# A change to a kernel

A Trainium2 kernel in raw Bass. Each change is traced through the code before it is run; then its result is given, and at the end why.

## The inputs

From the reference program:

~~~python
kernel_name = 'mk_metaformer_d2_conv_nchw256_r4_5c0ffc'
~~~

The reference program's inputs, by name, type and shape:

~~~text
x: float32 [4, 64, 56, 56]
L0_conv_conv1_w: float32 [16, 64]
L0_conv_bn_gamma: float32 [16]
L0_conv_bn_beta: float32 [16]
L0_conv_bn_mean: float32 [16]
L0_conv_bn_var: float32 [16]
L0_conv_conv2_w: float32 [196, 16]
L0_conv_conv2_b: float32 [196]
L0_ffn_gate_w: float32 [64, 16]
L0_ffn_gate_b: float32 [16]
L0_ffn_w1: float32 [16, 64, 128]
L0_ffn_w2: float32 [16, 64, 128]
L0_ffn_w3: float32 [16, 128, 64]
L1_conv_S1s: float32 [48, 64, 3, 3]
L1_conv_S2s: float32 [6, 72, 64]
L1_conv_U1s: float32 [6, 8, 64]
L1_conv_U2s: float32 [432, 64, 3, 3]
L1_conv_bias: float32 [64]
L1_ffn_U_i: float32 [64, 64]
L1_ffn_V_i: float32 [64, 64]
L1_ffn_b_i: float32 [64]
L1_ffn_U_f: float32 [64, 64]
L1_ffn_V_f: float32 [64, 64]
L1_ffn_b_f: float32 [64]
L1_ffn_U_c: float32 [64, 64]
L1_ffn_V_c: float32 [64, 64]
L1_ffn_b_c: float32 [64]
L1_ffn_U_o: float32 [64, 64]
L1_ffn_V_o: float32 [64, 64]
L1_ffn_b_o: float32 [64]
~~~

## The kernel

This version passes the check below. Parts that the changes do not touch are left out, as marked.

~~~python
import concourse.bass as bass
from concourse import mybir
from collections import namedtuple
from contextlib import ExitStack
F32 = mybir.dt.float32
F16 = mybir.dt.float16
I32 = mybir.dt.int32
U32 = mybir.dt.uint32
ACT = mybir.ActivationFunctionType
ALU = mybir.AluOpType
AX = mybir.AxisListType
B, C, H, W = 4, 64, 56, 56
Q = B // 2
TOK = Q * W
K7, PAD7 = 7, 3
G, GC, CR = 4, 16, 16
E, HID = 16, 128
TERMS, RANK = 6, 8
LR = TERMS * RANK
LK = 108
NK = TERMS * RANK * 9 // LK
HALF = W // 2
LN_C_EPS, LN_T_EPS, BN_EPS = 1e-6, 1e-5, 1e-5
GSCALE, WSCALE, XSCALE = 0.5, 64.0, 2.0 ** -3
O_MAX = 1.0 - 2.0 ** -24
HSCALE = 2.0 ** -14
GRID = 1.5 * 2.0 ** 13
CMHALF, CONE, CZERO, CHALF = range(4)
LEAD = 4
LAG = 6
XN_ROWS = PAD7 + H + LEAD
N3_TOP = 5
N3_ROWS = N3_TOP + H + 3
X_ROWS = H + LEAD + 1
FIRST = LEAD + 4
EG = 2
NG = E // EG
NT = K7
Places = namedtuple("Places", """MEAN MEAN_ORDER XC SQ VAR VE RSB RSC CONV1 RELU RED H1 SI H2 DB VV DBS HD W3 TAPA PA TAPD PROD CONV
LOGIT LG MAX IDX NM TANH PW GAT IXF DM DT DP DPLO DUPX X4 DUP XS OUT3 OUT2 PRE0 COPY RSE""")
def main_places():
    s = [12 + 5 * k for k in range(NG)]
    return Places(
        MEAN=(0, 1), MEAN_ORDER=(0, 1), XC=(1, 2), SQ=3, VAR=(4, 5), VE=6, RSB=(10, 11), RSC=12,
        CONV1=2, RELU=(4, 5), RED=7,
        H1=s, SI=[t + 1 for t in s], H2=[t + 1 for t in s], DB=[t + 2 for t in s], VV=[(t + 2, t + 3) for t in s],
        DBS=[t + 4 for t in s[:-1]] + [s[-1] + 3], HD=[],
        W3=[(t + 8, t + 9) for t in s[:-1]] + [(s[-1] + 5, s[-1] + 6)],
        TAPA=[t + 3 for t in s[:NT]], PA=[], TAPD=[(t + 4, t + 5) for t in s[:NT]], PROD=[(t + 4, t + 5) for t in s[:NT]],
        CONV=[2, 6, 7, 14, 19, 24, 29, 34, 39],
        LOGIT=16, LG=18, MAX=23, IDX=28, NM=24, TANH=27, PW=29,
        GAT=0, IXF=3, DM=((4, 5), (6, 8)), DT=(8, 9), DP=10, DPLO=11, DUPX=44, X4=47, DUP=54, XS=55, OUT3=54, OUT2=53,
        PRE0={51: (0, 1, 2), 52: (3, 4), 53: (5, 6), 54: (7, 8)}, COPY=None, RSE=None)
def head_places():
    s = [12 + 5 * k for k in range(NG)]
    return Places(
        MEAN=(2, 6), MEAN_ORDER=(1, 0), XC=(4, 7), SQ=8, VAR=(15, 15), VE=16, RSB=(27, 27), RSC=28,
        CONV1=0, RELU=(1, 1), RED=2,
        H1=[3] + [t + 2 for t in s[:-1]], SI=[4] + [t + 3 for t in s[:-1]], H2=[7] + [t + 3 for t in s[:-1]],
        DB=s, VV=[(t + 1, t + 1) for t in s], DBS=[], HD=[t + 3 for t in s],
        W3=[(t + 5, t + 5) for t in s],
        TAPA=[5] + [t + 4 for t in s[:NT - 1]], PA=[6] + s[1:NT], TAPD=[(t + 1, t + 1) for t in s[:NT]],
        PROD=[(t + 2, t + 2) for t in s[:NT]],
        CONV=[13, 15, 20, 25, 30, 35, 42, 45, 48],
        LOGIT=41, LG=46, MAX=47, IDX=49, NM=48, TANH=50, PW=51,
        GAT=0, IXF=0, DM=((0, 0), (0, 0)), DT=(1, 1), DP=2, DPLO=3, DUPX=50, X4=51, DUP=53, XS=54, OUT3=54, OUT2=54,
        PRE0={55: tuple(range(9))}, COPY=5, RSE=23)
OUT_FREE_AT = (13, 48)
PRODUCTS = 3 + 2 * 3
PRE1_AT = {3: (0, 1, 2, 3, 4), 6: (5, 6, 7, 8)}
SLOT = (2, 0, 1)
MAIN, HEAD = main_places(), head_places()
COMPOSE_AT = ({19: 4, 24: 4, 29: 4, 34: 4, 39: 4, 44: 4}, {14: 4, 19: 4, 24: 4, 29: 4, 34: 4, 39: 1})
SEL_AT, WMHI_AT, W3S_AT, RECHI_AT, RECNEG_AT = (29, 30), (29, 30), 31, 33, 52
CONST_AT, IDUP_AT, SELZ_AT = 30, 35, 40
WMLO_AT, RECLO_AT, WC_AT = (33, 38, 43, 48), (14, 19, 24, 29, 34, 39), (45, 51)
def build_program(nc, x, conv1_w, bn_gamma, bn_beta, bn_mean, bn_var, conv2_w, conv2_b, gate_w, gate_b,
                  w1, w2, w3, S1s, S2s, U1s, U2s, conv_bias, U_i, V_i, b_i, U_c, V_c, b_c, U_o, V_o, b_o, out):
    with ExitStack() as ctx:
        def sb(name, shape, dt=F32):
            return ctx.enter_context(nc.sbuf_tensor(name, shape, dt))
        def pb(name):
            return ctx.enter_context(nc.psum_tensor(name, [128, 512], F32))
        def sem(name):
            return ctx.enter_context(nc.semaphore(name))
        X = sb("X", [128, X_ROWS, Q, W])
        XN = sb("XN", [128, XN_ROWS, Q, W + 2 * PAD7])
        N3 = sb("N3", [128, N3_ROWS, Q, W + 2])
        SL = sb("SL", [128, 4, Q, W])
        XC = sb("XC", [128, 4, Q, W])
        SQ = sb("SQ", [128, 4, Q, W])
        VE = sb("VE", [TOK, 4, 2])
        RS_Y = sb("RS_Y", [TOK, 4, 2])
        RSE = sb("RSE", [TOK, 4, 2, C])
        RSB = sb("RSB", [128, 4, Q, W])
        CST = sb("CST", [128, 4])
# ... lines 97 to 108 left out
        REP = sb("REP", [33, 128])
        W2T = sb("W2T", [33, G * K7 * K7])
        BNV = sb("BNV", [CR, 4])
        BNT = sb("BNT", [CR, 4])
        BNS = sb("BNS", [CR, 2])
        BN = sb("BN", [96, 2])
        PM3 = sb("PM3", [96, 3, 2])
        PM = sb("PM", [128, 2])
        MHI = sb("MHI", [128, 1])
        MLO = sb("MLO", [128, 1])
# ... lines 119 to 122 left out
        WT = sb("WT", [128, K7 * K7, 2, G, GC], F16)
        RED = sb("RED", [128, TOK], F16)
        ACC = sb("ACC", [128, 4 * TOK])
        PD = sb("PD", [128, 4 * TOK])
        PA = sb("PA", [128, 3 * TOK])
        STG = sb("STG", [128, 2, E, HID])
        WM = sb("WM", [128, 2, 2, E, HID], F16)
        W3 = sb("W3", [128, E, C])
        GW = sb("GW", [128, 2, E])
        GB = sb("GB", [1, 2, E])
        GBB = sb("GBB", [TOK, 2, E])
        SEL = sb("SEL", [128, 2, E, HID], F16)
        DP = sb("DP", [128, TOK], F16)
        DH = sb("DH", [2 * E, TOK], F16)
        XS = sb("XS", [128, 2 * TOK], F16)
        LG = sb("LG", [TOK, 2, E])
        MX = sb("MX", [TOK, 2, 8])
        NMX = sb("NMX", [TOK, 2])
        IX = sb("IX", [TOK, 2, 8], U32)
        IXF = sb("IXF", [TOK, 2, 8])
        PT = sb("PT", [TOK, 2])
        PW = sb("PW", [TOK, 2, 2])
        DM = sb("DM", [TOK, 2, 2, E])
        IOTI = sb("IOTI", [TOK, E], I32)
        IOT = sb("IOT", [TOK, E])
        SI = sb("SI", [128, EG * 2 * TOK])
        VV = sb("VV", [128, EG * 2 * TOK])
        DBS = sb("DBS", [128, EG * 2 * TOK])
        HD = sb("HD", [128, 2, EG, 2, TOK])
# ... lines 152 to 155 left out
        WC = sb("WC", [128, 9, 128])
        CB = sb("CB", [128, 1])
        UF = sb("UF", [128, 3, C])
        UH = sb("UH", [128, 3, C], F16)
        UL = sb("UL", [128, 3, C], F16)
        UX = sb("UX", [128, 2, 3, 2, C], F16)
        BF = sb("BF", [33, 3, C])
        BH = sb("BH", [33, 3, C], F16)
        BX = sb("BX", [128, 3, 2, C], F16)
        ONEH = sb("ONEH", [128, TOK], F16)
        VF = sb("VF", [128, 3, C])
        VH = sb("VH", [128, 3, C], F16)
        VW = sb("VW", [128, 3, 2, C], F16)
        VB = sb("VB", [128, 3, 2, C], F16)
        ONE = sb("ONE", [1, TOK])
        HIST = sb("HIST", [128, W, B])
        G6 = sb("G6", [128, B, 6])
        O5 = sb("O5", [128, B, 5])
        HR = sb("HR", [128, B], F16)
        H5 = sb("H5", [128, B, 5], F16)
        OUT = sb("OUT", [128, Q, W])
        ID = sb("ID", [128, 128])
        IDUP = sb("IDUP", [128, 2, 2, 128], F16)
        MEAN = sb("MEAN", [128, 128])
        MEAN2 = sb("MEAN2", [128, 2])
        GATES = [pb(f"GATES{k}") for k in range(2)]
        CT = pb("CT")
        TAPB = pb("TAPB")
        H1B = pb("H1B")
        H2B = pb("H2B")
        DB = pb("DB")
        YB = pb("YB")
        ADD3 = CT[:, 0:12].rearrange("z (b k) -> z b k", k=3)
        CELL = CT[:, 16:28].rearrange("z (b k) -> z b k", k=3)
        TC5 = CT[:, 32:52].rearrange("z (b k) -> z b k", k=5)
        gates = [g[:, 0:HALF * B * 3].rearrange("z (k b t) -> z t b k", b=B, k=3) for g in GATES]
        REDF = TAPB[64:96, TOK:2 * TOK]
        YE, YC = YB[:, 0:TOK], YB[:, TOK:2 * TOK]
        LOGITS = YB[0:TOK, 2 * TOK:2 * TOK + 2 * E]
        DT = TAPB[0:2 * E, 0:TOK]
        X4D = GATES[0][:, 0:2 * TOK]
        def means(lstm):
            return ((H1B, H2B) if lstm else GATES)
        def variance(lstm):
            return H2B[0:TOK, 0:8] if lstm else CT[0:TOK, 128:136]
        def spread(lstm):
            return DB if lstm else GATES[1]
        def logits(lstm):
            return LOGITS if lstm else CT[0:TOK, 144:144 + 2 * E]
        def last_taps(lstm, k):
            return TAPB if lstm or k == 0 else GATES[0]
        def dispatch(lstm):
            return DT if lstm else YB[0:2 * E, 256:256 + TOK]
        def sems(names):
            return [sem(n) for n in names.split()]
        (ld_x, ld_rest, ld_w, ld_u, ld_row, ld_inv, ld_exp, set_pool, set_act, set_dve, set_pe, setup_step, mean_set, rep_set, bns_set, w2m_set, wt_set, wc_set, h_set,
         rec_hi, rec_lo, rec_set, w3_set, wm_hi, wm_lo, lead_mean, lead_xc, lead_sq, lead_var, lead_ve, lead_rs, lead_rsb, lead_rsc, lead_xn) = sems(
            "ld_x ld_rest ld_w ld_u ld_row ld_inv ld_exp set_pool set_act set_dve set_pe setup_step mean_set rep_set bns_set w2m_set wt_set wc_set h_set "
            "rec_hi rec_lo rec_set w3_set wm_hi wm_lo lead_mean lead_xc lead_sq lead_var lead_ve lead_rs lead_rsb lead_rsc lead_xn")
        (mean_done, xc_done, sq_done, var_done, ve_done, rs_step, rsb_done, rsc_done, xn_done, xn4_done, xd_step, cp_ready, cp_step) = \
            norm_sems = sems(
            "mean_done xc_done sq_done var_done ve_done rs_step rsb_done rsc_done xn_done xn4_done xd_step cp_ready cp_step")
        (conv1_done, relu_done, redlo_done, tapa_done, cpa_done, pa_done, tapd_done, prod_done, acc_step, slot1_done) = inv_sems = sems(
            "conv1_done relu_done redlo_done tapa_done cpa_done pa_done tapd_done prod_done acc_step slot1_done")
        (logit_done, gat_ready, gat_step, nm_done, tanh_done, pw_done, ixf_done, dm_done, dT_done, dp_step, dup_done,
# ... lines 221 to 232 left out
        E_SKIP, C_SKIP = 2, 4
# ... lines 234 to 237 left out
        N_X = 2 * Q
# ... lines 239 to 242 left out
        def col(v):
            return v.rearrange("(a b) -> a b", b=1)
        def row(v):
            return v.rearrange("(a b) -> a b", a=1)
        halves = [slice(64 * p, 64 * p + 64) for p in range(2)]
        REC_SCALES = ((slice(0, 1), GSCALE), (slice(1, 3), 0.5 * GSCALE))
        def x_loads(a, b):
            return [(X[64 * p:64 * p + 64, a:b, q, :], x_dram[p, :, q, a:b, :]) for p in range(2) for q in range(Q)]
# ... lines 251 to 268 left out
        def _(sp):
            sp.wait_ge(set_pool, 4)
            for dst, src in inv_loads[2:]:
                sp.dma_start(dst, src).then_inc(ld_inv, 16)
            for n, c in enumerate(counted):
                sp.sem_inc(c, 16 if c is ostored else 1 + left_out.get(c, 0))
                if n == len(counted) // 2:
                    for dst, src in inv_loads[:2]:
                        sp.dma_start(dst, src).then_inc(ld_inv, 16)
            for dst, src in row_loads:
                sp.dma_start(dst, src).then_inc(ld_row, 16)
            for dst, src in u_loads:
                sp.dma_start(dst, src).then_inc(ld_u, 16)
            for dst, src in exp_loads:
                sp.dma_start(dst, src).then_inc(ld_exp, 16)
            for dst, src in w_loads:
                sp.dma_start(dst, src).then_inc(ld_w, 16)
            for dst, src in x_loads(FIRST, H):
                sp.dma_start(dst, src).then_inc(ld_rest, 16)
            with sp.Fori(0, H) as r:
                sp.wait_ge(oadd_done, 1 + 2 * r + 2)
                for p in range(2):
                    sp.dma_start(out_v[p, :, r, :, :], OUT[64 * p:64 * p + 64, :, :]).then_inc(ostored, 16)
            sp.wait_ge(ostored, 16 + 32 * H)
        def rows(engine, a, b):
            return nc.Fori(a, b, engines=bass.OrderedEngineSet([engine.engine]), hint_back_edge=True,
                           head_slot={engine.engine: 0})
        def const(k, like):
            shape = list(like.shape)
            c = CST[0:shape[0], k:k + 1]
            for _ in range(len(shape) - 2):
                c = c.unsqueeze(1)
            return c.broadcast_to(shape)
        def window(row_j, i, j0, n):
            a = XN[:, row_j + i, :, j0:j0 + W]
            return bass.AP(a.tensor, a.offset, [a.ap[0], [1, n], a.ap[1], a.ap[2]])
        RSN = 3
        CPN = 4
        XDN = 4
        ACN = 2 * NT + 1
        GAT = 3
        def rsqrt_spread(pool, done, base):
            pool.tensor_tensor(RS_Y[:, :, :], VE[:, :, :], const(CMHALF, VE[:, :, :]), ALU.pow).then_inc(done, 1)
            pool.wait_ge(done, base + 1)
            for k in range(2):
                pool.tensor_tensor(RSE[:, 2 * k:2 * k + 2], RS_Y[:, 2 * k:2 * k + 2].unsqueeze(3).broadcast_to([TOK, 2, 2, C]),
                                   const(CONE, RSE[:, 2 * k:2 * k + 2]), ALU.mult).then_inc(done, 1)
        def out_half(pool, j, half):
            r = j - LAG
            ws = slice(half * HALF, (half + 1) * HALF)
            pool.wait_ge(h_done, 1 + r * W + (half + 1) * HALF)
            pool.wait_ge(ostored, 16 + 32 * r)
            for p in range(2):
                h = HIST[64 * p:64 * p + 64, ws, :].rearrange("z w (q p) -> z p q w", p=2)[:, p]
                pool.tensor_tensor(OUT[64 * p:64 * p + 64, :, ws], h,
                                   CST[64 * p:64 * p + 64, CHALF:CHALF + 1].unsqueeze(1).broadcast_to([64, Q, HALF]),
                                   ALU.mult).then_inc(ocopy_done, 1)
            pool.wait_ge(ocopy_done, 1 + 4 * r + 2 * half + 2)
            pool.tensor_tensor(OUT[:, :, ws], OUT[:, :, ws], RES4[:, :, ws], ALU.add).then_inc(oadd_done, 1)
        def acc(k):
            return 2 * k - 1 if k else 0
        def accumulate(pool, j, k):
            a = 1 + ACN * j + acc(k)
            pool.wait_ge(pa_done, 1 + NT * j + k + 1)
            if k == 0:
                pool.wait_ge(prod_done, 1 + 2 * NT * j + 2)
            else:
                pool.wait_ge(acc_step, a)
            pool.tensor_tensor(ACC[:, 0:3 * TOK], ACC[:, 0:3 * TOK], PA[:, :], ALU.add).then_inc(acc_step, 1)
            if k:
                pool.wait_ge(prod_done, 1 + 2 * NT * j + 2 * k + 2)
                pool.wait_ge(acc_step, a + 1)
                pool.tensor_tensor(ACC[:, :], ACC[:, :], PD[:, :], ALU.add).then_inc(acc_step, 1)
        def slot1(pool, j):
            n = 1 + ACN * j + 2 * NT - 1
            pool.wait_ge(acc_step, n)
            pool.tensor_tensor(ACC[:, 0:2 * TOK], ACC[:, 0:2 * TOK], ACC[:, 2 * TOK:4 * TOK], ALU.add).then_inc(acc_step, 1)
            pool.wait_ge(acc_step, n + 1)
            pool.tensor_tensor(ACC[:, 0:TOK], ACC[:, 0:TOK], ACC[:, TOK:2 * TOK], ALU.add).then_inc(acc_step, 1)
            pool.wait_ge(acc_step, n + 2)
            pool.wait_ge(cp_step, 1 + CPN * j + 4)
            pool.tensor_tensor(SL[:, 1], ACC[:, 0:TOK].rearrange("z (q w) -> z q w", q=Q), X[:, j, :, :],
                               ALU.add).then_inc(slot1_done, 1)
        def pool_head_row(pool, j):
# ... lines 353 to 368 left out
            pool.tensor_tensor(XN2[:, :].rearrange("z (q w) -> z q w", q=Q), XC[:, 1], RSB[:, 1], ALU.mult).then_inc(xn_done, 1)
            if pre:
                pool.tensor_tensor(XN4[:, :].rearrange("z (q w) -> z q w", q=Q), XC[:, 3], RSB[:, 3], ALU.mult).then_inc(xn4_done, 1)
            else:
                pool.sem_inc(xn4_done, 1)
            accumulate(pool, j, 4)
            digits = ((XD2, XN2), (XD4, XN4)) if pre else ((XD2, XN2),)
            for k, (xd, xn) in enumerate(digits):
                pool.tensor_tensor(xd[:, 0].rearrange("z (q w) -> z q w", q=Q), XC[:, 2 * k + 1], RSB[:, 2 * k + 1],
                                   ALU.mult).then_inc(xd_step, 1)
            if not pre:
                pool.sem_inc(xd_step, 1)
            accumulate(pool, j, 5)
# ... lines 382 to 384 left out
            for xd, xn in digits:
                pool.tensor_tensor(xd[:, 1], xn[:, :], xd[:, 0], ALU.subtract).then_inc(xd_step, 1)
            if not pre:
                pool.sem_inc(xd_step, 1)
            accumulate(pool, j, 6)
            slot1(pool, j)
        def pool_row(pool, j, involution):
# ... lines 392 to 426 left out
            for xd, xn in ((XD2, XN2), (XD4, XN4)):
                pool.tensor_tensor(xd[:, 1], xn[:, :], xd[:, 0], ALU.subtract).then_inc(xd_step, 1)
            a = 1 + ACN * j
            for k in range(NG):
# ... lines 431 to 457 left out
            else:
                pool.wait_ge(cp_step, 1 + CPN * j + 4)
                pool.tensor_tensor(SL[:, 1], CST[:, CZERO:CZERO + 1].unsqueeze(1).broadcast_to([128, Q, W]),
                                   CST[:, CZERO:CZERO + 1].unsqueeze(1).broadcast_to([128, Q, W]), ALU.mult).then_inc(slot1_done, 1)
            pool.wait_ge(slot1_done, 1 + j + 1)
            out_half(pool, j, 1)
        @block.gpsimd
        def _(pool):
            pool.memset(W1C[:, :, :, :], 0.0).then_inc(set_pool, 1)
            pool.memset(W2T[:, :], 0.0).then_inc(set_pool, 1)
            pool.memset(BF[:, :, :], 0.0)
            pool.memset(GW[:, :, :], 0.0).then_inc(set_pool, 1)
            for k, v in ((CMHALF, -0.5), (CONE, 1.0), (CZERO, 0.0), (CHALF, 0.5)):
                last = pool.memset(CST[:, k:k + 1], v)
            last.then_inc(set_pool, 1)
            pool.memset(ID[:, :], 0.0).then_inc(set_pool, 1)
            pool.wait_ge(set_pool, 5)
            pool.affine_select(out=ID[:, :], in_=ID[:, :], compare_op=ALU.not_equal, fill=1.0, base=0,
                               pattern=[[-1, 128]], channel_multiplier=1).then_inc(set_pool, 1)
            pool.memset(PM3[:, :, :], 1.0).then_inc(set_pool, 1)
            pool.wait_ge(set_pool, 7)
            pool.affine_select(out=PM3[:, :, :], in_=PM3[:, :, :], compare_op=ALU.is_ge, fill=0.0, base=0,
                               pattern=[[-32, 3], [-CR, 2]], channel_multiplier=1).then_inc(set_pool, 1)
            pool.wait_ge(set_pool, 8)
            pool.affine_select(out=PM3[:, :, :], in_=PM3[:, :, :], compare_op=ALU.is_ge, fill=0.0, base=CR - 1,
                               pattern=[[32, 3], [CR, 2]], channel_multiplier=-1).then_inc(set_pool, 1)
            pool.iota(IOTI[:, :], pattern=[[1, E]], base=0, channel_multiplier=0).then_inc(set_pool, 1)
            pool.memset(SL[:, :, :, :], 0.0).then_inc(set_pool, 1)
            pool.memset(X[:, H:X_ROWS], 0.0).then_inc(set_pool, 1)
            pool.memset(IX[:, :, :], 0)
            pool.memset(PW[:, :, :], 0.0)
            for r in (RES2A, RES2, RES3A, RES3):
                last = pool.memset(r[:, :, :], 0.0)
            last.then_inc(set_pool, 1)
            for w in (0, W + 1):
                pool.memset(N3[:, :, :, w:w + 1], 0.0)
            pool.wait_ge(ld_x, 16 * N_X)
            pool.wait_ge(set_pool, 13)
            pool.tensor_copy(SL[:, 0], X[:, LEAD, :, :]).then_inc(lead_xn, 1)
            pool.wait_ge(ld_inv, 16 * len(inv_loads))
            pool.tensor_scalar(BNT[:, 0:1], BNV[:, 3:4], BN_EPS, None, ALU.add).then_inc(set_pool, 1)
            pool.memset(BNT[:, 1:2], -0.5).then_inc(set_pool, 1)
            pool.wait_ge(set_pool, 15)
            pool.tensor_tensor(BNT[:, 2:3], BNT[:, 0:1], BNT[:, 1:2], ALU.pow).then_inc(set_pool, 1)
            pool.wait_ge(lead_ve, 1)
            rsqrt_spread(pool, lead_rs, 0)
            pool.wait_ge(lead_rsc, 2)
            pool.wait_ge(set_dve, 1)
            for i in range(LEAD):
                pool.tensor_tensor(XN[:, i + PAD7, :, PAD7:PAD7 + W], XC[:, i], RSB[:, i], ALU.mult).then_inc(lead_xn, 1)
            for j in range(LAG):
                if j == 2:
                    pool.wait_ge(ld_rest, 16 * N_X)
                pool_head_row(pool, j)
            with rows(pool, LAG, H) as j:
                pool_row(pool, j, True)
            with rows(pool, H, H + LAG) as j:
                pool_row(pool, j, False)
        def act_fill(act, j, t, involution, lstm, experts, pre):
            P = MAIN if lstm else HEAD
# ... lines 518 to 526 left out
            if t == P.COPY:
# ... lines 528 to 531 left out
                for dst, src in ((RES2, RES2A), (RES3, RES3A)):
                    act.activation(dst[:, :, :], src[:, :, :], ACT.Copy).then_inc(cp_step, 1)
                act.wait_ge(cp_step, 1 + CPN * j + 2)
                act.activation(RES4A[:, :, :], SL[:, 3], ACT.Copy).then_inc(res4a_done, 1)
                act.activation(RES2A[:, :, :], SL[:, 1], ACT.Copy).then_inc(cp_step, 1)
                act.activation(RES3A[:, :, :], SL[:, 2], ACT.Copy).then_inc(cp_step, 1)
            if t == P.RSE:
                act.wait_ge(rs_step, 1 + RSN * j + 1)
                for k in range(2):
                    act.activation(RSE[:, 2 * k:2 * k + 2], RS_Y[:, 2 * k:2 * k + 2].unsqueeze(3).broadcast_to([TOK, 2, 2, C]),
                                   ACT.Copy).then_inc(rs_step, 1)
            if t == P.RSC:
                act.wait_ge(rsb_done, 1 + j + 1)
# ... lines 545 to 547 left out
            if involution:
# ... lines 549 to 556 left out
                if lstm and t in P.TAPA:
                    k = P.TAPA.index(t)
                    act.wait_ge(tapa_done, 1 + NT * j + k + 1)
                    act.wait_ge(acc_step, 1 + ACN * j + (acc(k - 1) + 1 if k else 0))
                    act.activation(PA[:, :], TAPB[:, 0:3 * TOK], ACT.Copy).then_inc(cpa_done, 1)
            if t == P.NM:
                act.wait_ge(gat_step, 1 + GAT * j + 2)
                act.activation(NMX[:, :], MX[:, :, 1], ACT.Copy, scale=-0.5).then_inc(nm_done, 1)
            if t == P.TANH:
                act.wait_ge(nm_done, 1 + j + 1)
                for p in range(2):
                    act.activation(PT[:, p:p + 1], MX[:, p, 0:1], ACT.Tanh, scale=0.5, bias=NMX[:, p:p + 1]).then_inc(tanh_done, 1)
            if t == P.PW:
                act.wait_ge(tanh_done, 1 + 2 * j + 2)
                act.wait_ge(dm_done, 1 + 2 * j + 2)
                for m, v in ((0, 0.5), (1, -0.5)):
                    act.activation(PW[:, :, m], PT[:, :], ACT.Copy, scale=v, bias=0.5).then_inc(pw_done, 1)
            if t == P.DP:
                act.wait_ge(dT_done, 1 + j + 1)
                for dst in (DP, DH):
                    act.activation(dst[0:2 * E, :], dispatch(lstm), ACT.Copy).then_inc(dp_step, 1)
            if t == P.XS:
                act.wait_ge(dup_done, 1 + j + 1)
                act.activation(XS[:, :], H1B[:, 0:2 * TOK], ACT.Copy).then_inc(xs_done, 1)
            if pre and t == P.X4:
                act.wait_ge(dupx_done, 1 + j + 1)
                act.activation(X4S[:, :], X4D[:, :], ACT.Copy, scale=XSCALE).then_inc(x4_done, 1)
            if experts and t in P.SI:
                k = P.SI.index(t)
                act.wait_ge(h1_done, 1 + NG * j + k + 1)
                act.wait_ge(v_done, 1 + 2 * NG * j + 2 * k)
                act.activation(SI[:, :], H1B[:, 0:EG * 2 * TOK], ACT.Silu, scale=1 / WSCALE).then_inc(si_done, 1)
            if experts and lstm and t in P.DBS:
                k = P.DBS.index(t)
                act.wait_ge(db_done, 1 + NG * j + k + 1)
                act.wait_ge(hd_done, 1 + NG * j + k)
                act.activation(DBS[:, :], DB[:, 0:EG * 2 * TOK], ACT.Copy).then_inc(dbs_done, 1)
        def act_registers(act, j, t, involution):
            P = MAIN
# ... lines 596 to 619 left out
            if t in P.DBS:
                k = P.DBS.index(t)
                act.to_reg(1 + NG * j + k + 1)
                act.to_reg(1 + NG * j + k)
        def act_row(act, j, involution, lstm, experts, pre):
            for t in range(W):
                if lstm:
                    n = (j - LAG) * W + t
                    c, w = divmod(t, HALF)
                    act.wait_ge(gates_done, 1 + n + 1)
                    act.activation(G6[:, :, 2:5], gates[c][:, w, :, :], ACT.Tanh, scale=1 / GSCALE).then_inc(step_in, 1)
                    act_registers(act, j, t, involution)
                    act.wait_ge(step_in, 1 + 2 * n + 2)
# ... lines 633 to 638 left out
        def act_head_row(act, j):
            for t in range(W):
                act_fill(act, j, t, True, False, j >= E_SKIP, j >= C_SKIP)
                if j == 0:
                    for k, a in enumerate((0, 32)):
                        if t == SEL_AT[k]:
                            act.activation(SEL[a:a + 2 * E, :, :, :].rearrange("z p e n -> z (p e) n"),
                                           ID[a:a + 2 * E, a:a + 2 * E].unsqueeze(2).broadcast_to([2 * E, 2 * E, HID]),
                                           ACT.Copy).then_inc(set_act, 1)
                for k in range(2):
                    if j == 1 and t == WMHI_AT[k]:
                        act.wait_ge(ld_exp, 16 * len(exp_loads))
                        act.activation(WM[:, k, 0], STG[:, k], ACT.Copy, scale=WSCALE).then_inc(wm_hi, 1)
                if j == 1 and t == W3S_AT:
                    act.activation(W3[:, :, :], W3[:, :, :], ACT.Copy, scale=1.0 / WSCALE).then_inc(w3_set, 1)
                if j == 2 and t == RECHI_AT:
                    act.wait_ge(ld_w, 16 * len(w_loads))
                    for g, a in REC_SCALES:
                        n = g.stop - g.start
                        act.activation(BH[:, g, :], BF[:, g, :], ACT.Copy, scale=a).then_inc(rec_hi, 1)
                        act.activation(UX[:, 0, g, :, :], UF[:, g, :].unsqueeze(2).broadcast_to([128, n, 2, C]), ACT.Copy,
                                       scale=a / XSCALE).then_inc(rec_hi, 1)
                        act.activation(VH[64:128, g, :], VF[64:128, g, :], ACT.Copy, scale=0.5 / HSCALE * a).then_inc(rec_hi, 1)
                        act.activation(VW[0:64, g, :, :], VF[0:64, g, :].unsqueeze(2).broadcast_to([64, n, 2, C]), ACT.Copy,
                                       scale=0.5 / HSCALE * a).then_inc(rec_hi, 1)
                    act.wait_ge(rec_hi, 8)
                    act.activation(BX[0:1, :, :, :], BH[0:1, :, :].unsqueeze(2).broadcast_to([1, 3, 2, C]), ACT.Copy)\
                        .then_inc(rec_set, 1)
                if j == 3 and t == RECNEG_AT:
                    act.wait_ge(rec_lo, 6)
                    act.activation(VB[:, :, :, :], VW[:, :, :, :], ACT.Copy, scale=HSCALE).then_inc(rec_set, 1)
        @block.scalar
        def _(act):
            for dst, src in x_loads(0, FIRST):
                act.dma_start(dst, src).then_inc(ld_x, 16)
            act.wait_ge(set_pool, 4)
            act.activation(PT[:, 0:1], CST[0:TOK, CZERO:CZERO + 1], ACT.Copy)
            act.wait_ge(lead_xc, 1)
            act.activation(SQ[:, :, :, :], XC[:, :, :, :], ACT.Square).then_inc(lead_sq, 1)
            act.wait_ge(lead_var, 1)
            act.activation(VE[:, :, :], H2B[0:TOK, 0:8].rearrange("z (s p) -> z s p", s=4), ACT.Copy, bias=LN_C_EPS)\
                .then_inc(lead_ve, 1)
            act.wait_ge(w2m_set, 1)
            for g in range(1, G):
                last = act.activation(WT[:, :, 1, g, :], W2M[:, 1, g, :].unsqueeze(2).broadcast_to([128, K7 * K7, GC]), ACT.Copy)
            last.then_inc(wt_set, 1)
            act.wait_ge(lead_rsb, 1)
            act.activation(RSB[:, :, :, :].rearrange("z s q w -> z (s q w)"), DB[:, 0:4 * TOK], ACT.Copy).then_inc(lead_rsc, 2)
            act.wait_ge(set_dve, 3)
            for j in range(LAG):
                act_head_row(act, j)
            with rows(act, LAG, H) as j:
                act_row(act, j, True, True, True, True)
            with rows(act, H, H + LAG) as j:
                act_row(act, j, False, True, True, True)
        def dve_fill(dve, j, t, involution, lstm, experts, pre):
            P = MAIN if lstm else HEAD
            for n, k in enumerate(P.MEAN_ORDER):
                if t == P.XC[n]:
                    s = slice(2 * k, 2 * k + 2)
                    dve.wait_ge(mean_done, 1 + 2 * j + n + 1)
                    dve.tensor_tensor(XC[:, s].rearrange("z s q w -> z (s q w)"), SL[:, s].rearrange("z s q w -> z (s q w)"),
                                      means(lstm)[k][:, 0:2 * TOK], ALU.subtract).then_inc(xc_done, 1)
            if involution and t == P.RED:
                dve.wait_ge(relu_done, 1 + 2 * j + 2)
# ... lines 704 to 744 left out
            if t == P.DPLO:
                dve.wait_ge(dp_step, 1 + 3 * j + 2)
                dve.tensor_tensor(DP[32:64, :], dispatch(lstm), DH[:, :], ALU.subtract).then_inc(dp_step, 1)
            if lstm and t == OUT_FREE_AT[0]:
                dve.wait_ge(ocopy_done, 1 + 4 * (j - LAG))
# ... lines 750 to 800 left out
        def fill_registers(dve, j, t, involution, lstm, experts):
            P = MAIN if lstm else HEAD
            if not lstm:
                return
            if t < W - 1:
                n = (j - LAG) * W + t + 1
                dve.to_reg(1 + n + 1)
                dve.to_reg(1 + 2 * n + 2)
            if t == P.GAT:
                dve.to_reg(1 + 2 * j)
                dve.to_reg(1 + j)
                dve.to_reg(1 + GAT * j)
            for n, k in enumerate(P.MEAN_ORDER):
                if t == P.XC[n]:
                    dve.to_reg(1 + 2 * j + n + 1)
            if t == P.DM[0][0] or t == P.LG:
                dve.to_reg(1 + j + 1)
            if t == P.RED:
                dve.to_reg(1 + 2 * j + 2)
            if t == P.DPLO:
                dve.to_reg(1 + 3 * j + 2)
            if t == OUT_FREE_AT[0]:
                dve.to_reg(1 + 4 * (j - LAG))
            if t == OUT_FREE_AT[1]:
                dve.to_reg(1 + 4 * (j - LAG) + 2)
            if t == P.OUT2 or t == P.OUT3:
                dve.to_reg(1 + NG * (j + 1))
            if t == P.MAX:
                dve.to_reg(1 + GAT * j + 1)
                dve.to_reg(1 + 2 * j)
            if t == P.IDX:
                dve.to_reg(1 + GAT * j + 2)
            for k in range(NG):
                if experts and t == P.VV[k][0]:
                    dve.to_reg(1 + NG * j + k + 1)
                if involution and k < NT and t in P.PROD[k]:
                    h = P.PROD[k].index(t)
                    dve.to_reg(1 + 2 * NT * j + 2 * k + h + 1)
                    dve.lower_ap(window(j, k, 2 * h, 2))
        def h_times_c(dve, t):
            dve.scalar_tensor_tensor(out=ADD3[:, :, 2], in0=HIST[:, t, :], scalar=0.5, in1=CELL[:, :, 2],
                                     op0=ALU.mult, op1=ALU.mult).then_inc(step_in, 1)
        def dve_row(dve, j, first, before, involution, lstm, experts, pre):
            for t in range(W):
                if lstm:
                    n = (j - LAG) * W + t
                    if t == 0:
                        dve.wait_ge(h_done, before)
                        h_times_c(dve, W - 1)
                    dve.wait_ge(step_in, first if t == 0 else 1 + 2 * n + 2)
                    dve.tensor_tensor_scan(CELL.rearrange("z b k -> z (b k)"), G6[:, :, :].rearrange("z b k -> z (b k)")[:, 0::2],
                                           ADD3.rearrange("z b k -> z (b k)"), 0.0, op0=ALU.mult, op1=ALU.add)\
                        .then_inc(cell_done, 1)
                    fill_registers(dve, j, t, involution, lstm, experts)
                    if t == W - 1:
                        dve.reg_add(first, first, 2 * W)
                        dve.reg_add(before, before, W)
                    dve.wait_ge(o1_done, 1 + n + 1)
                    dve.reciprocal(O5[:, :, 3], O5[:, :, 1]).then_inc(rec_done, 1)
                    dve.wait_ge(t_done, 1 + n + 1)
                    dve.scalar_tensor_tensor(out=HR[:, :], in0=O5[:, :, 1], scalar=HSCALE, in1=TC5[:, :, 0], op0=ALU.mult, op1=ALU.mult)\
                        .then_inc(hd1_done, 1)
                    dve.wait_ge(rec_done, 1 + n + 1)
                    dve.tensor_tensor_scan(H5[:, :, :].rearrange("z b k -> z (b k)"), O5[:, :, :].rearrange("z b k -> z (b k)"),
                                           TC5.rearrange("z b k -> z (b k)"), 0.0, op0=ALU.mult, op1=ALU.add)\
                        .then_inc(hd2_done, 1)
                    dve.tensor_tensor(HIST[:, t, :], O5[:, :, 1], TC5[:, :, 0], ALU.mult).then_inc(h_done, 1)
                    if t < W - 1:
                        dve.wait_ge(h_done, 1 + n + 1)
                        h_times_c(dve, t)
                dve_fill(dve, j, t, involution, lstm, experts, pre)
        steps = [0]
        def link(dve, ins):
            steps[0] += 1
            ins.then_inc(setup_step, 1)
            dve.wait_ge(setup_step, steps[0])
        def dve_head_row(dve, j):
            for t in range(W):
# ... lines 879 to 892 left out
                for n in range(4):
                    if j == 1 and t == WMLO_AT[n]:
                        k, half = divmod(n, 2)
                        e = slice(half * E // 2, (half + 1) * E // 2)
                        dve.wait_ge(wm_hi, k + 1)
                        dve.scalar_tensor_tensor(out=WM[:, k, 1, e], in0=STG[:, k, e], scalar=WSCALE, in1=WM[:, k, 0, e],
                                                 op0=ALU.mult, op1=ALU.subtract).then_inc(wm_lo, 1)
                if j == 3 and t in RECLO_AT:
                    n, part = divmod(RECLO_AT.index(t), 3)
                    g, a = REC_SCALES[n]
                    dve.wait_ge(rec_hi, 8)
                    for m in range(2):
                        if part == 0:
                            last = dve.scalar_tensor_tensor(out=UX[:, 1, g, m, :], in0=UF[:, g, :], scalar=a / XSCALE,
                                                            in1=UX[:, 0, g, m, :], op0=ALU.mult, op1=ALU.subtract)
                        elif part == 1:
                            last = dve.scalar_tensor_tensor(out=BX[32:33, g, m, :], in0=BF[32:33, g, :], scalar=a,
                                                            in1=BH[32:33, g, :], op0=ALU.mult, op1=ALU.subtract)
                        else:
                            last = dve.scalar_tensor_tensor(out=VW[64:128, g, m, :], in0=VF[64:128, g, :], scalar=0.5 / HSCALE * a,
                                                            in1=VH[64:128, g, :], op0=ALU.mult, op1=ALU.subtract)
                    last.then_inc(rec_lo, 1)
                if j == 1 and t in WC_AT:
                    h = halves[WC_AT.index(t)]
                    dve.wait_ge(wc_set, 1)
                    dve.tensor_scalar(WC[h, 0:8, h], DB[0:64, 0:8 * C].rearrange("z (k c) -> z k c", k=8),
                                      1.0 / (2 * TERMS), None, ALU.mult)
                    dve.tensor_scalar(WC[h, 8, h], H2B[0:64, 0:C], 1.0 / (2 * TERMS), None, ALU.mult).then_inc(h_set, 1)
        @block.vector
        def _(dve):
# ... lines 923 to 931 left out
            dve.memset(XN[:, PAD7:, :, PAD7 + W:], 0.0).then_inc(set_dve, 1)
            dve.wait_ge(lead_mean, 1)
            dve.tensor_tensor(XC[:, :, :, :], X[:, 0:LEAD], H1B[:, 0:4 * TOK].rearrange("z (s q w) -> z s q w", s=4, q=Q),
                              ALU.subtract).then_inc(lead_xc, 1)
            for tile_, v in ((REP, 0.0), (PM, 1.0), (MHI, 0.0), (MLO, 0.0), (RED, 1.0), (ONE, 1.0), (DP, 0.0), (XS, 0.0)):
                link(dve, dve.memset(tile_[:], v))
# ... lines 938 to 950 left out
            link(dve, dve.tensor_tensor(BNT[:, 3:4], BNS[:, 0:1], BNV[:, 2:3], ALU.mult))
            dve.tensor_tensor(BNS[:, 1:2], BNV[:, 1:2], BNT[:, 3:4], ALU.subtract).then_inc(bns_set, 1)
            dve.wait_ge(set_pe, 1)
            link(dve, dve.tensor_copy(W2HI[:, :], YB[:, 0:G * K7 * K7]))
# ... lines 955 to 983 left out
        def prefill(pe, c, k):
            if k < 3:
                return pe.matmul(GATES[c][:, SLOT[k] * TOK:(SLOT[k] + 1) * TOK], BX[:, k].rearrange("z m c -> z (m c)"),
                                 ONEH[:, :], start=(k == 0), stop=False, skip_group_check=True)
            d, g = divmod(k - 3, 3)
            xs = X4S[:, :].rearrange("z (p q w) -> z p q w", p=2, q=Q)[:, :, :, c * HALF:(c + 1) * HALF]
            return pe.matmul(GATES[c][:, SLOT[g] * TOK:(SLOT[g] + 1) * TOK].rearrange("z (q p t) -> z p q t", q=Q, p=2),
                             UX[:, d, g].rearrange("z m c -> z (m c)"), xs, start=False, stop=False, skip_group_check=True)
        def variances(pe, bank, a, b):
            for k in range(a, b):
                last = pe.matmul(bank[:, 2 * k:2 * k + 2], SQ[:, k].rearrange("z q w -> z (q w)"), MEAN2[:, :],
                                 start=True, stop=True, skip_group_check=True)
            return last
        def spread_rs(pe, bank, a, b):
            for k in range(a, b):
                last = pe.matmul(bank[:, k * TOK:(k + 1) * TOK], RSE[:, k].rearrange("z p c -> z (p c)"),
                                 ID[0:TOK, 0:TOK], start=True, stop=True, skip_group_check=True)
            return last
        def taps(pe, bank, i, j0, a, b):
            for m in range(a, b):
                last = pe.matmul(bank[:, m * TOK:(m + 1) * TOK], WT[:, i * K7 + j0 + m].rearrange("z p g c -> z (p g c)"),
                                 RED[:, :], start=(m == 0), stop=True, skip_group_check=True)
            return last
        def expert_in(pe, bank, which, k):
            for m in range(EG):
                for part in range(2):
                    last = pe.matmul(bank[:, m * 2 * TOK:(m + 1) * 2 * TOK], WM[:, which, part, EG * k + m, :], XS[:, :],
                                     start=(m == 0 and part == 0), stop=(part == 1), skip_group_check=True)
            return last
        def expert_out(pe, k, m, first):
            for p in range(2):
                last = pe.matmul(YE[64 * p:64 * p + 64, :], W3[:, EG * k + m, :], HD[:, k % 2, m, p, :],
                                 start=first, stop=(k == NG - 1 and m == EG - 1), skip_group_check=True)
            return last
        def duplicate(pe, bank, xd):
            for p in range(2):
                for d in range(2):
                    last = pe.matmul(bank[:, p * TOK:(p + 1) * TOK], IDUP[:, d, p, :], xd[:, d, :],
                                     start=(p == 0 and d == 0), stop=(d == 1), skip_group_check=True)
            return last
        def pe_fill(pe, j, t, involution, lstm, experts, pre):
            P = MAIN if lstm else HEAD
# ... lines 1026 to 1185 left out
        def multiply_loaded(pe, out, weights, moving):
            return pe.add_instruction(mybir.InstMatmult(
                name=nc.get_next_instruction_name(), engine=mybir.EngineType.PE, start_tensor_calc=False, stop_tensor_calc=True,
                ldweights=False, tile_size=(128, 128), tile_position=(0, 0), bass_skip_group_check=True,
                ins=[pe.lower_ap(moving), pe.lower_ap(weights)], outs=[pe.lower_ap(out)]))
        def pe_registers(pe, j, t, involution):
            P = MAIN
# ... lines 1193 to 1237 left out
            if t == P.DUPX or t == P.DUP:
                pe.to_reg(1 + 4 * j + 4)
        def pe_row(pe, j, involution, lstm, experts, pre):
            for t in range(W):
                if lstm:
# ... lines 1243 to 1255 left out
        def compose(pe, a, b):
            for n in range(a, b):
                k, m = divmod(n, NK + 1)
                bank, c = (DB, C * k) if k < 8 else (H2B, 0)
                if m == 0:
                    last = pe.matmul(bank[0:64, c:c + C], S1[:, :, k], U1[:, :], start=True, stop=False, skip_group_check=True)
                else:
                    last = pe.matmul(bank[0:64, c:c + C], U2[:, m - 1, :, k], S2[:, m - 1, :], start=False, stop=(m == NK),
                                     skip_group_check=True)
            return last
        def pe_head_row(pe, j):
            n = sum(COMPOSE_AT[0].values()) if j else 0
            if j == E_SKIP:
                pe.wait_ge(wm_lo, 4)
                pe.wait_ge(w3_set, 1)
                pe.wait_ge(set_act, 3)
                pe.wait_ge(h_set, 2)
            if j == C_SKIP:
                pe.wait_ge(rec_set, 2)
            for t in range(W):
                if j == 0 and t == HEAD.DUP:
                    pe.wait_ge(set_dve, 4)
                pe_fill(pe, j, t, True, False, j >= E_SKIP, j >= C_SKIP)
                if j < 2 and t in COMPOSE_AT[j]:
                    if n == 0:
# ... lines 1281 to 1286 left out
        def _(pe):
            pe.wait_ge(mean_set, 1)
            pe.wait_ge(ld_x, 16 * N_X)
            pe.matmul(H1B[:, 0:4 * TOK], MEAN[:, :], X[:, 0:LEAD].rearrange("z s q w -> z (s q w)"), start=True, stop=True)\
                .then_inc(lead_mean, 1)
            pe.wait_ge(lead_sq, 1)
            variances(pe, variance(True), 0, LEAD).then_inc(lead_var, 1)
            pe.wait_ge(rep_set, 1)
            pe.wait_ge(ld_inv, 16 * len(inv_loads))
            pe.matmul(YB[:, 0:G * K7 * K7], REP[:, :], W2T[:, :], start=True, stop=True, skip_group_check=True).then_inc(set_pe, 1)
            pe.wait_ge(set_pool, 6)
            pe.wait_ge(lead_rs, RSN)
            spread_rs(pe, spread(True), 0, LEAD).then_inc(lead_rsb, 1)
            pe.wait_ge(bns_set, 1)
            pe.matmul(TAPB[0:96, 256:258], REP[0:CR, 0:96], BNS[:, :], start=True, stop=True, skip_group_check=True)
            pe.wait_ge(ld_row, 16 * len(row_loads))
            pe.matmul(TAPB[0:TOK, 300:300 + 2 * E], ONE[0:1, 0:TOK], GB[0:1, :, :].rearrange("z p e -> z (p e)"), start=True,
                      stop=True, skip_group_check=True).then_inc(set_pe, 1)
            pe.wait_ge(set_dve, 3)
            pe.wait_ge(lead_xc, 1)
            pe.wait_ge(lead_xn, 1 + LEAD)
            pe.wait_ge(wt_set, 1)
            for j in range(LAG):
                pe_head_row(pe, j)
            with rows(pe, LAG, H) as j:
                pe_row(pe, j, True, True, True, True)
            with rows(pe, H, H + LAG) as j:
                pe_row(pe, j, False, True, True, True)
_INS = ["x", "L0_conv_conv1_w", "L0_conv_bn_gamma", "L0_conv_bn_beta", "L0_conv_bn_mean", "L0_conv_bn_var",
# ... lines 1316 to 1319 left out
def kernel(**inputs):
# ... lines 1321 to 1326 left out
    for name in _INS:
        a = _np.ascontiguousarray(inputs[name])
        arrays[f"in_{name}_dram"] = a
        args.append(nc.dram_tensor(f"in_{name}_dram", a.shape, _mybir.dt.from_np(a.dtype), kind="ExternalInput").ap())
    args.append(nc.dram_tensor("out_0_dram", (B, C, H, W), F32, kind="ExternalOutput").ap())
# ... lines 1332 to 1335 left out
~~~

## The check

Each version is built for the chip and then run in the instruction-level simulator with its race detector on. The run must end, and the outputs must be finite and agree with the reference within bounds. A version can fail by a data race, a semaphore race, a deadlock, NaN or inf, wrong values, a read of memory that it has not written, or a refusal by the build. The simulator fills memory that was never written with NaN and refuses most reads of bytes that still belong to an earlier tile.

## Change 1, to the kernel above

~~~diff
--- before.py
+++ after.py
@@ -73,7 +73,7 @@
 COMPOSE_AT = ({19: 4, 24: 4, 29: 4, 34: 4, 39: 4, 44: 4}, {14: 4, 19: 4, 24: 4, 29: 4, 34: 4, 39: 1})
 SEL_AT, WMHI_AT, W3S_AT, RECHI_AT, RECNEG_AT = (29, 30), (29, 30), 31, 33, 52
 CONST_AT, IDUP_AT, SELZ_AT = 30, 35, 40
-WMLO_AT, RECLO_AT, WC_AT = (33, 38, 43, 48), (14, 19, 24, 29, 34, 39), (45, 51)
+WMLO_AT, WC_AT = (33, 38, 43, 48), (45, 51)
 def build_program(nc, x, conv1_w, bn_gamma, bn_beta, bn_mean, bn_var, conv2_w, conv2_b, gate_w, gate_b,
                   w1, w2, w3, S1s, S2s, U1s, U2s, conv_bias, U_i, V_i, b_i, U_c, V_c, b_c, U_o, V_o, b_o, out):
     with ExitStack() as ctx:
@@ -209,9 +209,9 @@
         def sems(names):
             return [sem(n) for n in names.split()]
         (ld_x, ld_rest, ld_w, ld_u, ld_row, ld_inv, ld_exp, set_pool, set_act, set_dve, set_pe, setup_step, mean_set, rep_set, bns_set, w2m_set, wt_set, wc_set, h_set,
-         rec_hi, rec_lo, rec_set, w3_set, wm_hi, wm_lo, lead_mean, lead_xc, lead_sq, lead_var, lead_ve, lead_rs, lead_rsb, lead_rsc, lead_xn) = sems(
+         rec_scaled, rec_hi, rec_lo, rec_sub, rec_set, w3_set, wm_hi, wm_lo, lead_mean, lead_xc, lead_sq, lead_var, lead_ve, lead_rs, lead_rsb, lead_rsc, lead_xn) = sems(
             "ld_x ld_rest ld_w ld_u ld_row ld_inv ld_exp set_pool set_act set_dve set_pe setup_step mean_set rep_set bns_set w2m_set wt_set wc_set h_set "
-            "rec_hi rec_lo rec_set w3_set wm_hi wm_lo lead_mean lead_xc lead_sq lead_var lead_ve lead_rs lead_rsb lead_rsc lead_xn")
+            "rec_scaled rec_hi rec_lo rec_sub rec_set w3_set wm_hi wm_lo lead_mean lead_xc lead_sq lead_var lead_ve lead_rs lead_rsb lead_rsc lead_xn")
         (mean_done, xc_done, sq_done, var_done, ve_done, rs_step, rsb_done, rsc_done, xn_done, xn4_done, xd_step, cp_ready, cp_step) = \
             norm_sems = sems(
             "mean_done xc_done sq_done var_done ve_done rs_step rsb_done rsc_done xn_done xn4_done xd_step cp_ready cp_step")
@@ -372,6 +372,15 @@
             else:
                 pool.sem_inc(xn4_done, 1)
             accumulate(pool, j, 4)
+            if j == 3:
+                pool.wait_ge(rec_hi, 4)
+                for m in range(2):
+                    pool.tensor_tensor(UX[:, 1, :, m, :], UF[:, :, :], UX[:, 0, :, m, :], ALU.subtract).then_inc(rec_sub, 1)
+                    pool.wait_ge(rec_sub, 2 * m + 1)
+                    pool.tensor_tensor(VW[64:128, :, m, :], VF[64:128, :, :], VH[64:128, :, :], ALU.subtract).then_inc(rec_lo, 1)
+                    pool.wait_ge(rec_lo, m + 1)
+                    pool.tensor_tensor(BX[32:33, :, m, :], BF[32:33, :, :], BH[32:33, :, :], ALU.subtract).then_inc(rec_sub, 1)
+                    pool.wait_ge(rec_sub, 2 * m + 2)
             digits = ((XD2, XN2), (XD4, XN4)) if pre else ((XD2, XN2),)
             for k, (xd, xn) in enumerate(digits):
                 pool.tensor_tensor(xd[:, 0].rearrange("z (q w) -> z q w", q=Q), XC[:, 2 * k + 1], RSB[:, 2 * k + 1],
@@ -654,18 +663,19 @@
                 if j == 2 and t == RECHI_AT:
                     act.wait_ge(ld_w, 16 * len(w_loads))
                     for g, a in REC_SCALES:
-                        n = g.stop - g.start
-                        act.activation(BH[:, g, :], BF[:, g, :], ACT.Copy, scale=a).then_inc(rec_hi, 1)
-                        act.activation(UX[:, 0, g, :, :], UF[:, g, :].unsqueeze(2).broadcast_to([128, n, 2, C]), ACT.Copy,
-                                       scale=a / XSCALE).then_inc(rec_hi, 1)
-                        act.activation(VH[64:128, g, :], VF[64:128, g, :], ACT.Copy, scale=0.5 / HSCALE * a).then_inc(rec_hi, 1)
-                        act.activation(VW[0:64, g, :, :], VF[0:64, g, :].unsqueeze(2).broadcast_to([64, n, 2, C]), ACT.Copy,
-                                       scale=0.5 / HSCALE * a).then_inc(rec_hi, 1)
-                    act.wait_ge(rec_hi, 8)
+                        act.activation(BF[:, g, :], BF[:, g, :], ACT.Copy, scale=a).then_inc(rec_scaled, 1)
+                        act.activation(UF[:, g, :], UF[:, g, :], ACT.Copy, scale=a / XSCALE).then_inc(rec_scaled, 1)
+                        act.activation(VF[:, g, :], VF[:, g, :], ACT.Copy, scale=0.5 / HSCALE * a).then_inc(rec_scaled, 1)
+                    act.wait_ge(rec_scaled, 6)
+                    act.activation(BH[:, :, :], BF[:, :, :], ACT.Copy).then_inc(rec_hi, 1)
+                    act.activation(UX[:, 0, :, :, :], UF[:, :, :].unsqueeze(2).broadcast_to([128, 3, 2, C]), ACT.Copy).then_inc(rec_hi, 1)
+                    act.activation(VH[64:128, :, :], VF[64:128, :, :], ACT.Copy).then_inc(rec_hi, 1)
+                    act.activation(VW[0:64, :, :, :], VF[0:64, :, :].unsqueeze(2).broadcast_to([64, 3, 2, C]), ACT.Copy).then_inc(rec_hi, 1)
+                    act.wait_ge(rec_hi, 4)
                     act.activation(BX[0:1, :, :, :], BH[0:1, :, :].unsqueeze(2).broadcast_to([1, 3, 2, C]), ACT.Copy)\
                         .then_inc(rec_set, 1)
                 if j == 3 and t == RECNEG_AT:
-                    act.wait_ge(rec_lo, 6)
+                    act.wait_ge(rec_lo, 2)
                     act.activation(VB[:, :, :, :], VW[:, :, :, :], ACT.Copy, scale=HSCALE).then_inc(rec_set, 1)
         @block.scalar
         def _(act):
@@ -851,7 +861,8 @@
                     dve.tensor_tensor_scan(CELL.rearrange("z b k -> z (b k)"), G6[:, :, :].rearrange("z b k -> z (b k)")[:, 0::2],
                                            ADD3.rearrange("z b k -> z (b k)"), 0.0, op0=ALU.mult, op1=ALU.add)\
                         .then_inc(cell_done, 1)
-                    fill_registers(dve, j, t, involution, lstm, experts)
+                    if t:
+                        fill_registers(dve, j, t, involution, lstm, experts)
                     if t == W - 1:
                         dve.reg_add(first, first, 2 * W)
                         dve.reg_add(before, before, W)
@@ -865,6 +876,8 @@
                                            TC5.rearrange("z b k -> z (b k)"), 0.0, op0=ALU.mult, op1=ALU.add)\
                         .then_inc(hd2_done, 1)
                     dve.tensor_tensor(HIST[:, t, :], O5[:, :, 1], TC5[:, :, 0], ALU.mult).then_inc(h_done, 1)
+                    if t == 0:
+                        fill_registers(dve, j, t, involution, lstm, experts)
                     if t < W - 1:
                         dve.wait_ge(h_done, 1 + n + 1)
                         h_times_c(dve, t)
@@ -897,21 +910,6 @@
                         dve.wait_ge(wm_hi, k + 1)
                         dve.scalar_tensor_tensor(out=WM[:, k, 1, e], in0=STG[:, k, e], scalar=WSCALE, in1=WM[:, k, 0, e],
                                                  op0=ALU.mult, op1=ALU.subtract).then_inc(wm_lo, 1)
-                if j == 3 and t in RECLO_AT:
-                    n, part = divmod(RECLO_AT.index(t), 3)
-                    g, a = REC_SCALES[n]
-                    dve.wait_ge(rec_hi, 8)
-                    for m in range(2):
-                        if part == 0:
-                            last = dve.scalar_tensor_tensor(out=UX[:, 1, g, m, :], in0=UF[:, g, :], scalar=a / XSCALE,
-                                                            in1=UX[:, 0, g, m, :], op0=ALU.mult, op1=ALU.subtract)
-                        elif part == 1:
-                            last = dve.scalar_tensor_tensor(out=BX[32:33, g, m, :], in0=BF[32:33, g, :], scalar=a,
-                                                            in1=BH[32:33, g, :], op0=ALU.mult, op1=ALU.subtract)
-                        else:
-                            last = dve.scalar_tensor_tensor(out=VW[64:128, g, m, :], in0=VF[64:128, g, :], scalar=0.5 / HSCALE * a,
-                                                            in1=VH[64:128, g, :], op0=ALU.mult, op1=ALU.subtract)
-                    last.then_inc(rec_lo, 1)
                 if j == 1 and t in WC_AT:
                     h = halves[WC_AT.index(t)]
                     dve.wait_ge(wc_set, 1)
@@ -1271,7 +1269,8 @@
                 pe.wait_ge(set_act, 3)
                 pe.wait_ge(h_set, 2)
             if j == C_SKIP:
-                pe.wait_ge(rec_set, 2)
+                pe.wait_ge(rec_set, 1)
+                pe.wait_ge(rec_sub, 4)
             for t in range(W):
                 if j == 0 and t == HEAD.DUP:
                     pe.wait_ge(set_dve, 4)
~~~

### Trace

1. The diff, hunk by hunk.
- Constants: `RECLO_AT` goes.
- Semaphores: `rec_scaled` and `rec_sub` are added, in both the tuple and the name string at the same positions.
- `pool_head_row`, j == 3: after `accumulate(pool, j, 4)` six subtractions write `UX[:, 1]`, `VW[64:128]` and `BX[32:33]`, with `rec_sub` and `rec_lo`.
- `act_head_row`, j == 2: `BF`, `UF`, `VF` are scaled in place, then fp16 copies go to `BH`, `UX[:, 0]`, `VH[64:128]`, `VW[0:64]`. `rec_hi` totals 4. At j == 3 the `VB` copy waits `rec_lo` 2.
- `dve_row`: `fill_registers` for t == 0 moves from after the first scan to after the `HIST` write.
- `dve_head_row`: the RECLO block goes, with its wait `rec_hi, 8`.
- `pe_head_row`, j == 4: `rec_set, 2` becomes `rec_set, 1` plus `rec_sub, 4`.

2. ACT block at j = 2, t = 33. `act.wait_ge(ld_w, 16 * len(w_loads))` is still first. Two trips over `REC_SCALES` scale slices 0:1 and 1:3 of three tensors: 2 × 3 = 6 increments, and `act.wait_ge(rec_scaled, 6)` matches. Is any slice scaled twice? 0:1 and 1:3 are disjoint and cover all three gates. Do the new reads touch unwritten bytes? The old code read all of `BF[:, g, :]` (zeroed by `pool.memset(BF...)`), all of `UF`, and `VF` in both halves, 64:128 and 0:64; the new reads cover the same ranges. The four copies then raise `rec_hi` to 4, and `BX[0:1]` follows `act.wait_ge(rec_hi, 4)`. Each same-engine read after write has a wait.

3. Shapes of that block. `UF[:, :, :].unsqueeze(2).broadcast_to([128, 3, 2, C])` against `UX[:, 0, :, :, :]` is [128, 3, 2, 64] on both sides; the `VW[0:64]` copy is [64, 3, 2, 64] on both sides. `VH[64:128]` reads the same partitions 64 to 128. All operands are SBUF, legal for ACT.

4. Arithmetic. Old: hi = fp16(s·w), lo = s·w − hi. New: w' = s·w stored in fp32, hi = fp16(w'), lo = w' − hi. Scales for `BF` are 0.5 and 0.25; for `UF` 4 and 2; for `VF` 0.5·2^14·0.5 = 4096 and 2048. All are powers of two, so storing in fp32 loses nothing. Does anything else still want the unscaled tensors? The printed readers of `UF`, `BF`, `VF` are this block, the deleted DVE block and the new pool block, and the new one drops the scale. The values agree.

5. Pool block at j = 3. `pool.wait_ge(rec_hi, 4)` covers `UX[:, 0]`, `BH`, `VH`, and, since ACT passed `rec_scaled` 6 before, the scaled sources. Trip m = 0: UX makes `rec_sub` 1, wait 1; VW makes `rec_lo` 1, wait 1; BX makes `rec_sub` 2, wait 2. Trip m = 1: 3, wait 3; `rec_lo` 2, wait 2; 4, wait 4. Each count has one source, the pool, and each increment is waited before the next of its kind, so no wait can be met by another increment. Each operand pair and output is [128, 3, 64], [64, 3, 64] or [1, 3, 64]; partitions match at 0, 64 and 32. No PSUM operand is present, which the Trainium skill's GPSIMD page forbids. The fp32-minus-fp16 form into fp16 is elementwise, and that page describes that path as computing in fp32. The Q7 cores are not ordered between instructions by that page, but no subtraction reads another's output.

6. Who else writes those buffers? `BX` as a whole must be initialised somewhere: `prefill` contracts all 128 partitions. The writer is in lines left out. If it is the DVE's setup, the pool is behind it: `accumulate` waits `prod_done`, raised by DVE products issued after setup. If ACT or the pool did it, rec_hi or the pool's own waited work follows it. The writers of `VW[0:64]` (ACT) and `VW[64:128]` (pool), and of `BX[0:1]` and `BX[32:33]`, have disjoint partitions. No overlap arises.

7. Could the waits form a cycle? The pool's block needs ACT j = 2 t = 33, which depends only on earlier work and loads. It also stands behind `accumulate(…, 4)`, needing the fifth product: head `PROD[4]` is t = 32 + 2 = 34. ACT waits `rec_lo, 2` at j = 3, t = 52, after everything of its row needed up to then (RSC at 28, RSE at 23). The pool's later work, digits for DUP at t = 53, is independent of ACT's t = 52. So ACT waits for a pool that waits for DVE and PE work near t = 34. The order is acyclic. The pool's delay of `accumulate(…, 5)` only shifts time; its counts are on `acc_step`, untouched.

8. PE at j == 4. `prefill` reads `BX[:, k]`, `UX[:, d, g]`. `rec_set` 1 comes from the `BX[0:1]` copy, after ACT waited `rec_hi` 4, so `UX[:, 0]` and `BX[0:1]` are covered. `rec_sub` 4 covers `UX[:, 1]` and `BX[32:33]`, and, because the pool waited `rec_lo` 2 in between, `VW[64:128]` and its reads. `VW[0:64]` and `VH` are under `rec_hi` 4 as well.

9. What was lost: the wait for the second `rec_set`, the `VB` copy at j = 3, t = 52. Can PE read `VB` before it lands? `VB` carries the recurrent weights, which the LSTM step needs only from row 6. The exact reads in `pe_row` are left out. Between lie ACT's rows 4 and 5, issued after `VB`; ACT's queue is strict FIFO by the Trainium skill's PSUM page. `XS` for row 4 is produced by ACT at t = 54 with `xs_done`, and `expert_in` reads `XS` in later rows; `relu_done` likewise gates `RED` on DVE, which `taps` read on PE. An increment of a later ACT instruction stands for earlier ones in this program too: `last.then_inc(wt_set, 1)` covers three WT writes. So PE's row 6 comes behind a completion later than `VB`.

10. DVE removal. The lost `dve.wait_ge(rec_hi, 8)` protected only the deleted reads. Would any remaining wait ask for `rec_hi` 8 or `rec_lo` 6? Printed waits are now 4 and 2. Lines 879 to 892 of `dve_head_row` are left out and not guessed at.

11. Register move at t = 0. `fill_registers` there prepares 1 + (n+1) + 1 and the next `step_in` target, and for `GAT = 0` the targets used by `dve_fill`. Is anything using them before the new place? `dve.wait_ge(o1_done, 1 + n + 1)` at t = 0 uses n, not n + 1, and the first scan waits on `first`. `dve_fill` is called after both places. No `PROD` has t = 0 (the smallest is 16), so no window address moves. `first` and `before` advance at t = 55 only. The waits receive the same values.

12. Space: no buffer is added; two semaphores join the list. The riskiest access is PE's read of `VB` without `rec_set` 2, closed by later ACT increments on the in-order queue (`act.activation(XS[:, :], …).then_inc(xs_done, 1)`). Next is the pool's write of `UX[:, 1]`, closed by `pe.wait_ge(rec_sub, 4)`. The version is forecast to pass.

Verdict before the run: it passes the check (chance of passing: 86 in 100).

### Result

The version passed the check. It also gave the right result on a Trainium2 chip.

## Why change 1 passed

A near version failed with a data race:

~~~text
RaceCondition: Serialization hazard (Pool instruction with Q7 core 4 reading SBUF partitions 64-79 then Pool instruction with Q7 core 0 reading SBUF partitions 64-79): the earlier instruction is Pool instruction #122 and engine Pool is only synchronized with Pool instructions through #120 when the current instruction issues; two Q7 cores both reading, or both writing, the same 16 SBUF partitions at the same time can corrupt data and hang the Pool engine (seen on trn2 hardware). Make the Pool engine wait for the earlier instruction's completion before it issues the current one.
Earlier instruction:
[cut]
~~~

From that version to this one (the hunks that bear on the fault; 2 others are left out):

~~~diff
--- before.py
+++ after.py
@@ -376,8 +376,10 @@
                 pool.wait_ge(rec_hi, 4)
                 for m in range(2):
-                    pool.tensor_tensor(UX[:, 1, :, m, :], UF[:, :, :], UX[:, 0, :, m, :], ALU.subtract)
+                    pool.tensor_tensor(UX[:, 1, :, m, :], UF[:, :, :], UX[:, 0, :, m, :], ALU.subtract).then_inc(rec_sub, 1)
+                    pool.wait_ge(rec_sub, 2 * m + 1)
                     pool.tensor_tensor(VW[64:128, :, m, :], VF[64:128, :, :], VH[64:128, :, :], ALU.subtract).then_inc(rec_lo, 1)
-                    last = pool.tensor_tensor(BX[32:33, :, m, :], BF[32:33, :, :], BH[32:33, :, :], ALU.subtract)
-                last.then_inc(rec_set, 1)
+                    pool.wait_ge(rec_lo, m + 1)
+                    pool.tensor_tensor(BX[32:33, :, m, :], BF[32:33, :, :], BH[32:33, :, :], ALU.subtract).then_inc(rec_sub, 1)
+                    pool.wait_ge(rec_sub, 2 * m + 2)
             digits = ((XD2, XN2), (XD4, XN4)) if pre else ((XD2, XN2),)
             for k, (xd, xn) in enumerate(digits):
~~~

The easiest place to break is the run of Pool subtractions at j == 3. They start at different partitions: `UX[:, 1, :, m, :]` at 0, `VW[64:128, :, m, :]` at 64, `BX[32:33, :, m, :]` at 32. Q7 cores are counted from the operand's start partition, so partitions 64 to 79 belong to core 4 in the UX instruction and to core 0 in the VW instruction. Two cores can then touch the same 16 partitions at once.

The near version put no Pool wait between these instructions. Its message reports core 4 and then core 0 reading partitions 64-79, with Pool synchronized only through #120 when #122 was the earlier instruction. The pair is likely UX followed by VW; the message's instruction listing is cut. That two cores both reading, or both writing, the same 16 partitions is a hazard is the message's rule; the skill's GPSIMD page says only that consecutive Pool instructions are no barrier between cores.

In this version `pool.wait_ge(rec_sub, 2 * m + 1)` stands between UX and VW, `pool.wait_ge(rec_lo, m + 1)` between VW and BX, and `pool.wait_ge(rec_sub, 2 * m + 2)` after BX, before the next UX or the digits. `rec_sub` reaches 1, 2, 3, 4 and `rec_lo` 1, 2, each waited at once. PE's `pe.wait_ge(rec_sub, 4)` then covers `UX[:, 1]` and `BX[32:33]`.

The trace in hindsight. The forecast was right. Step 5 decided it by recounting every wait, but its reason falls short: "no subtraction reads another's output" treats only a data dependency as the danger, while the message shows that two cores merely reading the same partitions are a hazard. The waits it counted are what remove that. Step 11 says "No `PROD` has t = 0 (the smallest is 16)"; 16 is the MAIN smallest (12 + 4), which is the table used there, so it holds. Step 9 rested on left-out `pe_row` reads of `VB`; the pass supports it in the simulator and on the chip run, without naming the line. Step 6 left the initial writer of `BX` open; the pass settles that no unwritten read was reported.

To carry over. When elementwise work moves to Pool with operands starting at different partitions, check that each instruction waits for the completion of the one before it, even where the two share no data.
